# A change to a kernel

A Trainium2 kernel in raw Bass. Each change is traced through the code before it is run; then its result is given, and at the end why.

## The inputs

From the reference program:

~~~python
kernel_name = 'mk_perceiver_d2_seqx_r2_98d705'
~~~

The reference program's inputs, by name, type and shape:

~~~text
x: float32 [4, 128, 512]
ctx_1024: float32 [4, 2048, 512]
mask_1x1xSxS2_bk0: bool [1, 1, 128, 2048]
L0_xattn_Wq: float32 [512, 512]
L0_xattn_bq: float32 [512]
L0_xattn_Wk: float32 [512, 512]
L0_xattn_bk: float32 [512]
L0_xattn_Wv: float32 [512, 512]
L0_xattn_bv: float32 [512]
L0_xattn_Wo: float32 [512, 512]
L0_xattn_bo: float32 [512]
L0_attn_w_attn: float32 [512, 2056]
L0_attn_w_proj: float32 [1024, 512]
L0_attn_ln_w: float32 [64]
L0_ffn_rw1: float32 [512, 2048]
L0_ffn_rb1: float32 [2048]
L0_ffn_rw2: float32 [2048, 8]
L0_ffn_rb2: float32 [8]
L0_ffn_w1: float32 [8, 512, 2048]
L0_ffn_b1: float32 [8, 2048]
L0_ffn_w2: float32 [8, 2048, 512]
L0_ffn_b2: float32 [8, 512]
L1_xattn_Wq: float32 [512, 512]
L1_xattn_bq: float32 [512]
L1_xattn_Wk: float32 [512, 512]
L1_xattn_bk: float32 [512]
L1_xattn_Wv: float32 [512, 512]
L1_xattn_bv: float32 [512]
L1_xattn_Wo: float32 [512, 512]
L1_xattn_bo: float32 [512]
L1_xattn_gamma: float32 [512]
L1_xattn_beta: float32 [512]
L1_attn_ln_w: float32 [512]
L1_attn_ln_b: float32 [512]
L1_attn_tmk: float32 [512]
L1_attn_tmv: float32 [512]
L1_attn_tmr: float32 [512]
L1_attn_decay_w: float32 [512]
L1_attn_Wk: float32 [512, 512]
L1_attn_Wv: float32 [512, 512]
L1_attn_Wr: float32 [512, 512]
L1_attn_Wo: float32 [512, 512]
L1_ffn_router_w: float32 [512, 8]
L1_ffn_router_b: float32 [8]
L1_ffn_we_gate: float32 [8, 512, 512]
L1_ffn_we_up: float32 [8, 512, 512]
L1_ffn_we_down: float32 [8, 512, 512]
~~~

## The kernel

This version passes the check below. Parts that the changes do not touch are left out, as marked.

~~~python
from contextlib import ExitStack
import numpy as np
import concourse.bass as bass
from concourse import mybir
from concourse.alu_op_type import AluOpType as ALU
ACT = mybir.ActivationFunctionType
AX = mybir.AxisListType
F32 = mybir.dt.float32
F32R = mybir.dt.float32r
U8 = mybir.dt.uint8
U32 = mybir.dt.uint32
P = 128
D = 512
C = D // P
NB = 4
TOK = NB * P
# ... lines 17 to 23 left out
NE = 8
# ... lines 25 to 27 left out
class Mem:
# ... lines 29 to 32 left out
    def sb(self, name, shape, dt=F32):
        return self.ctx.enter_context(self.nc.sbuf_tensor(f"{self.stage}_{name}", shape, dt))
    def sem(self, name):
        self.sems.append(self.nc.alloc_semaphore(f"{self.stage}_{name}"))
        return self.sems[-1]
# ... lines 38 to 41 left out
class Steps:
    def __init__(self, engine, sem, turn=0, per_turn=0):
        self.engine, self.sem, self.base, self.n = engine, sem, turn * per_turn, 0
# ... lines 45 to 47 left out
    def mark(self, ins):
        ins.then_inc(self.sem, 1)
        self.n += 1
    def wait(self):
        self.engine.wait_ge(self.sem, self.base + self.n)
# ... lines 53 to 80 left out
def after(engine, sem, n):
    if n > 0:
        engine.wait_ge(sem, n)
def stage_cross(nc, k, name, t, L, x, x_in, mask, norm):
# ... lines 85 to 93 left out
    with ExitStack() as ctx:
# ... lines 95 to 116 left out
        ve, std, rstd = m.sb("ve", [P, NB]), m.sb("std", [P, NB]), m.sb("rstd", [P, NB])
        xn, xT, wqT = pr[:, 0], pr[:, 1], pt
        qf = v[:, 4:8, :]
        wk_raw, wv_raw = woT[:].rearrange("p c n -> p (c n)"), spare[:].rearrange("p c n -> p (c n)")
        sem = m.sem
# ... lines 122 to 124 left out
        var_done, std_done, xn_done, x_turned, xT_done = (sem(s) for s in ("var", "std", "xn_done", "x_turned", "xT_done"))
# ... lines 126 to 133 left out
        ps = k["ps"]
        S, TB, OB, KV = ps[0:4], ps[4:6], ps[6], ps[7]
# ... lines 136 to 143 left out
        with nc.Block() as block:
# ... lines 145 to 205 left out
            def _(pe):
# ... lines 207 to 219 left out
                def project_v(g, n):
# ... lines 221 to 229 left out
                    to = TB[0] if g == 0 else KV
# ... lines 231 to 353 left out
            def _(dve):
# ... lines 355 to 404 left out
                def max_of(u, h):
# ... lines 406 to 412 left out
                    if masked:
                        nc.vector.tensor_tensor_reduce(S[h][:], S[h][:], hidden[:, i * CH:(i + 1) * CH], -1.0, BIG,
                                                       ALU.add, ALU.min, into).then_inc(max_done, 1)
# ... lines 416 to 421 left out
                def keep_output(u):
# ... lines 423 to 429 left out
                    to = acc[:, b % 2, :] if i == 0 else part[:, i % 2, :]
                    dve.wait_ge(o_turned, u + 1)
                    nc.vector.tensor_copy(to[:, o * P:(o + 1) * P], OB[:, P:2 * P]).then_inc(oc_done, 1)
                def fold_max(g):
                    b, i = g // NCH, g % NCH
                    dve.wait_ge(max_done, HPT * C * (g + 1))
                    s.wait()
                    old = nmax[:, b % 2, 0, :] if i == 1 else low_run[:, (i - 1) % 2, :]
                    new, here = low_run[:, i % 2, :], nmax[:, b % 2, i, :]
# ... lines 439 to 441 left out
                    nc.vector.tensor_tensor(gap[:, 1, :], new, here, ALU.subtract).then_inc(gap_done, 1)
# ... lines 443 to 455 left out
                def finish(b):
                    dve.wait_ge(x_ready, NB)
                    dve.wait_ge(out_made, b + 1)
                    if norm:
                        nc.vector.tensor_tensor(y, KV[:], bo_row[:], ALU.add).then_inc(out_read, 1)
                    else:
                        nc.vector.tensor_tensor(x[:, b, :], x[:, b, :], KV[:], ALU.add).then_inc(out_read, 1)
# ... lines 463 to 467 left out
                def normalise_out(b):
# ... lines 469 to 472 left out
                    nc.vector.tensor_tensor(x[:, b, :], x[:, b, :], y, ALU.add).then_inc(done, 1)
# ... lines 474 to 529 left out
            def _(act):
                def split_weights(hi, src, arrived, split):
                    act.wait_ge(arrived, 16)
                    nc.scalar.copy(hi[:], src).then_inc(split, 1)
                def high_part(g, c):
# ... lines 535 to 537 left out
                    nc.scalar.copy(chi[:, g % 2, c, :], raw[:, c, :]).then_inc(chi_done, 1)
                def deviations():
                    act.wait_ge(var_done, 1)
                    nc.scalar.sqrt(std[:], ve[:]).then_inc(std_done, 1)
# ... lines 542 to 544 left out
                def keep_v(g, n):
# ... lines 546 to 548 left out
                    nc.scalar.copy(v[:, at % VR, :], (TB[0] if g == 0 else KV)[:]).then_inc(v_done, 1)
# ... lines 550 to 559 left out
                def keep_turned(u, n):
                    act.wait_ge(p_turned, T4 * u + n + 1)
                    after(act, pv_made, u)
                    nc.scalar.copy(pt[:, n, :], TB[1][:]).then_inc(pt_act, 1)
                def keep_output(u):
                    act.wait_ge(pv_made, u + 1)
                    nc.scalar.copy(oT[:, u % 2, :], OB[:, 0:P]).then_inc(oT_done, 1)
# ... lines 567 to 598 left out
                for u in range(LAST):
# ... lines 600 to 625 left out
                    if norm and u >= PER + 5 and (u - 5) % PER == 0:
                        b = (u - 5) // PER - 1
                        act.wait_ge(yvar, b + 1)
                        nc.scalar.sqrt(std[:, b:b + 1], ve[:, b:b + 1]).then_inc(ystd, 1)
def stage_retention(nc, k, t, x, x_out, slots):
# ... lines 631 to 634 left out
    with ExitStack() as ctx:
# ... lines 636 to 643 left out
        xn = m.sb("xn", [P, NB, D])
        xT = m.sb("xT", [P, NB, C, P])
# ... lines 646 to 662 left out
        ve, std, rstd = m.sb("ve", [P, NB]), m.sb("std", [P, NB]), m.sb("rstd", [P, NB])
        zero = m.sb("zero", [P, 1, D])
        S = {}
        for n in ("zero", "zeroed", "const_in", "wp_in", "filled", "lstep", "fstep", "bstep", "var", "std", "xn", "xturned", "xT", "proj", "proj_read",
# ... lines 667 to 669 left out
            S[n] = m.sem(n)
        w_in = [m.sem(f"w_in{g}") for g in range(NPJ)]
        ps, ps2 = k["ps"], k["ps2"]
        with nc.Block() as block:
# ... lines 674 to 701 left out
            def _(pe):
                def turn_x(b):
                    pe.wait_ge(S["xn"], b + 1)
# ... lines 705 to 707 left out
                def project(b):
                    pe.wait_ge(S["xT"], b + 1)
# ... lines 710 to 744 left out
                def scores(b):
                    pe.wait_ge(S["qk_copied"], 4 * b + 4)
                    after(pe, S["num_read"], 4 * b)
                    pe.wait_ge(S["xT"], NB)
# ... lines 749 to 802 left out
            def _(act):
                def keep_xT(b):
                    act.wait_ge(S["xturned"], b + 1)
                    nc.scalar.copy(xT[:, b].rearrange("p c t -> p (c t)"), ps[b][:]).then_inc(S["xT"], 1)
# ... lines 807 to 823 left out
                def keep_qk(b):
                    for i in range(4):
                        act.wait_ge(S["qk_turned"], 4 * b + i + 1)
                        dst = (qT if i < 2 else kT)[:, (i % 2) * 4:(i % 2 + 1) * 4, :].rearrange("p h t -> p (h t)")
                        nc.scalar.copy(dst, ps[4 + i % 2][:]).then_inc(S["qk_copied"], 1)
# ... lines 829 to 854 left out
                act.wait_ge(S["var"], 1)
                nc.scalar.sqrt(std[:], ve[:]).then_inc(S["std"], 1)
# ... lines 857 to 886 left out
            def _(dve):
                s = Steps(dve, S["lstep"])
                def normalise(b):
                    nc.vector.tensor_scalar(xn[:, b, :], x[:, b, :], mv[:, b, 0:1], rstd[:, b:b + 1],
                                            ALU.subtract, ALU.mult).then_inc(S["xn"], 1)
                def rotate(b):
# ... lines 893 to 906 left out
                    s.wait()
                    after(dve, S["qk_turned"], 4 * b)
                    nc.vector.tensor_tensor(qr[:], qkr[:, 0:QH], qks[:, 0:QH], ALU.add).then_inc(S["rotated"], 1)
                    s.mark(nc.vector.tensor_tensor(kr[:, :, 0, :], qkr[:, QH:ROT], qks[:, QH:ROT], ALU.add))
                    nc.vector.tensor_tensor(kr[:, :, 1, :], qkr[:, QH:ROT], qks[:, QH:ROT], ALU.add).then_inc(S["rotated"], 1)
                    s.wait()
# ... lines 913 to 918 left out
                def weigh(b):
# ... lines 920 to 925 left out
                    s.wait()
# ... lines 927 to 940 left out
                def standardise(b):
# ... lines 942 to 946 left out
                    nc.vector.tensor_scalar(col[:, 2, :], col[:, 4, :], 1.0 / RD, 1e-9, ALU.mult, ALU.add).then_inc(S["yvar"], 1)
# ... lines 948 to 954 left out
                def add_output(b):
                    dve.wait_ge(S["out_made"], b + 1)
                    nc.vector.tensor_tensor(x[:, b, :], x[:, b, :], ps[6][:], ALU.add).then_inc(S["res"], 1)
                for b in range(NB):
                    s.mark(nc.vector.bn_stats(stats[:, b, :], x[:, b, :]))
                s.wait()
                for b in range(NB):
                    s.mark(nc.vector.bn_aggr(mv[:, b, :], stats[:, b, :]))
                s.wait()
                nc.vector.tensor_scalar_add(ve[:], mv[:, :, 1], LN_EPS).then_inc(S["var"], 1)
                dve.wait_ge(S["std"], 1)
# ... lines 966 to 981 left out
def stage_experts(nc, k, name, t, x, x_out, xg, od, layer):
    HT = HID // P if layer == 0 else C
    GR = HT // C
    MORE = (2 * TOK - 1) // P
    NT = NE + MORE
    NG = NT * GR
    RW = 7 if layer == 0 else 4
    first = layer == 0
    LATE = 2
    EARLY = NT - LATE
# ... lines 992 to 1006 left out
    with ExitStack() as ctx:
        m = Mem(nc, ctx, name)
        big = m.sb("big", [P, C * HID] if first else [P, (NT - 1) * D])
        rows_in = big[:, 0:(NT - 1) * D].rearrange("p (i d) -> p i d", i=NT - 1)
# ... lines 1011 to 1015 left out
        xn, xT = m.sb("xn", [P, NB, D]), m.sb("xT", [P, C, TOK])
        xThi, xTlo = m.sb("xThi", [P, 2, C * P], F32R), m.sb("xTlo", [P, 2, C * P], F32R)
        hc, act_h = xT[:, 0:2, :], xT[:, 2:4, :]
        hhi, hlo = m.sb("hhi", [P, 2, C * P], F32R), m.sb("hlo", [P, 2, C * P], F32R)
        def xT_hi(c):
            return (xThi if c < 2 else xTlo)[:, c % 2, :]
        def xT_lo(c):
            return (hhi if c < 2 else hlo)[:, c % 2, :]
        ob = m.sb("ob", [P, 2, D])
        stats, mv = m.sb("stats", [P, NB, 6]), m.sb("mv", [P, NB, 2])
        ve, std, rstd = m.sb("ve", [P, NB]), m.sb("std", [P, NB]), m.sb("rstd", [P, NB])
        if first:
            rw1 = big[:].rearrange("p (g c h) -> p g c h", g=GR, c=C)
            rb1, hr = m.sb("rb1", [P, HT]), m.sb("hr", [P, HT, TOK])
# ... lines 1030 to 1036 stand in the diff
        RT = HT if first else C
        rw2, rw2_wide = m.sb("rw2", [P, RT, NE]), ob[:, 1, 0:RT * HD].rearrange("p (j e) -> p j e", j=RT)
# ... lines 1039 to 1046 stand in the diff
        logit = m.sb("logit", [P, NB, NE])
        best, bidx, bidf = m.sb("best", [P, NB, 8]), m.sb("bidx", [P, NB, 8], U32), m.sb("bidf", [P, NB, 8])
        gap, e2, e1 = m.sb("gap", [P, NB]), m.sb("e2", [P, NB]), m.sb("e1", [P, NB])
        prob = m.sb("prob", [P, NB, 2])
        number, first_slot, more_slot = m.sb("number", [P, NE]), m.sb("first_slot", [P, NE]), m.sb("more_slot", [P, NE])
        full, tile_no = m.sb("full", [P, NE, 3]), m.sb("tile_no", [P, MORE, NE])
        before = m.sb("before", [P, P])
        chosen, taken, seen = m.sb("chosen", [P, NB, 2, NE]), m.sb("taken", [P, NB, NE]), m.sb("seen", [P, NB + 1, NE])
        pair = m.sb("pair", [P, NE])
        over, extra, extra_end = m.sb("over", [P, NE, 3]), m.sb("extra", [P, NE]), m.sb("extra_end", [P, NE])
        extra_at, jump = m.sb("extra_at", [P, NE]), m.sb("jump", [P, NE])
        slot, slot2, slot3 = m.sb("slot", [P, NB, NE]), m.sb("slot2", [P, NB, NE]), m.sb("slot3", [P, NB, NE])
# ... lines 1059 to 1065 stand in the diff
        r1_in = [m.sem(f"r1_in{i}") for i in range(GR)]
        rhi_done, rlo_done = m.sem("rhi"), m.sem("rlo")
        hi_done, lo_done = [m.sem(f"hi{i}") for i in range(KINDS)], [m.sem(f"lo{i}") for i in range(KINDS)]
        x_turned, xhi_done, xlo_done = m.sem("x_turned"), m.sem("xhi"), m.sem("xlo")
        hid_made, up_made, kept, h_turned, silu_done = (m.sem(n) for n in ("hid", "up", "kept", "h_turned", "silu"))
        hhi_done, hlo_done, out_made, out_kept = (m.sem(n) for n in ("hhi", "hlo", "out_made", "out_kept"))
        od_done = [m.sem(f"od{i}") for i in range(2)]
        back_in = [m.sem(f"back{i}") for i in range(NB)]
        RWN = 48 if first else 32
# ... lines 1075 to 1080 stand in the diff
            def _(sp):
                owners = {}
                def load(n):
                    kind, g = stream[n]
# ... lines 1085 to 1087 left out
                    i, r = g // GR, g % GR
                    src = t[names[kind]][i * GR + r] if i < NE else \
                        t[names[kind]][bass.ds(owners[i] * GR + r, 1)].rearrange("o p n -> (o p) n")
                    sp.dma_start(raw[n % RW], src).then_inc(raw_in[n % RW], 16)
                if first:
                    rw1_of = t["L0_ffn_rw1"].rearrange("p c (g h) -> p g c h", g=GR)
                    sp.dma_start(rw1[:, 0], rw1_of[:, 0]).then_inc(r1_in[0], 16)
                    sp.dma_start(rb1[:], t["L0_ffn_rb1"]).then_inc(s_["rw_in"], 16)
                    sp.dma_start(rw1[:, 1], rw1_of[:, 1]).then_inc(r1_in[1], 16)
                    sp.dma_start(rw2[:], t["L0_ffn_rw2"]).then_inc(s_["rw_in"], 16)
                    sp.dma_start(rb2[:], t["L0_ffn_rb2"].partition_broadcast(P)).then_inc(s_["rw_in"], 16)
# ... lines 1099 to 1102 left out
                    sp.dma_start(b1[:], t["L0_ffn_b1"]).then_inc(s_["b_in"], 16)
                    sp.dma_start(b2[:], t["L0_ffn_b2"]).then_inc(s_["b_in"], 16)
                    load(2)
                    sp.wait_ge(s_["logits_made"], 1)
                else:
                    sp.dma_start(rw2[:], t["L1_ffn_router_w"]).then_inc(s_["rw_in"], 16)
                    sp.dma_start(rb2[:], t["L1_ffn_router_b"].partition_broadcast(P)).then_inc(s_["rw_in"], 16)
# ... lines 1110 to 1113 left out
                def load_rows(i):
                    a, b = CHUNK[i]
                    sp.dma_start(rows_in[:, a - 1:b - 1, :], xg[a * P:b * P, :].rearrange("(i p) d -> p i d", p=P)).then_inc(xg_in[i], 16)
                def load_owners():
                    sp.wait_ge(s_["owners"], 1)
                    for i in range(MORE):
                        owners[NE + i] = sp.value_load(owner_i[0:1, i:i + 1], min_val=0, max_val=NE - 1)
                        if first:
                            sp.dma_start(b1_more[:, i, :], t["L0_ffn_b1"][:, bass.ds(owners[NE + i] * HT, HT)]).then_inc(s_["b1_more"], 16)
                sp.wait_ge(s_["scattered"], 16 * 2 * NB)
                load_rows(0)
                for n in range(ahead, len(stream)):
# ... lines 1126 to 1131 stand in the diff
                    load(n)
                if x_out is not None:
                    for b in range(NB):
# ... lines 1135 to 1138 left out
            def _(pool):
# ... lines 1140 to 1143 left out
                for to, pattern, base in ((number[:], [[1, NE]], 0), (first_slot[:], [[P, NE]], 0),
                                          (more_slot[:], [[-P, NE]], (NE - 1) * P), (full[:], [[0, NE], [P, 3]], P),
                                          (tile_no[:], [[1, MORE], [0, NE]], 0), (in_tile[:], [[1, P]], 0),
                                          (in_late[:], [[P, LATE], [1, P]], EARLY * P)):
                    nc.gpsimd.iota(to, pattern=pattern, base=base, channel_multiplier=0,
                                   allow_small_or_imprecise_dtypes=True).then_inc(s_["cut"], 1)
                pool.wait_ge(s_["filled"], 1)
                pool.wait_ge(s_["rw_in"], RWN)
                nc.gpsimd.tensor_copy(rw2_wide[:, :, 0:NE], rw2[:]).then_inc(s_["wide"], 1)
                pool.wait_ge(s_["slots"], 1)
# ... lines 1154 to 1169 stand in the diff
                    nc.gpsimd.indirect_dma_start(out=back[:, i, :], out_offset=None, in_=od[0:EARLY * P, :],
                                                 in_offset=bass.IndirectOffsetOnAxis(ap=back_i[:, i:i + 1], axis=0)) \
                        .then_inc(back_in[i // 2], 16)
            @block.tensor
            def _(pe):
                idle_products(pe, k, ps[3], 14)
                for c in range(C):
                    pe.wait_ge(s_["xn"], NB)
                    if c >= 2:
                        pe.wait_ge(s_["xT"], c - 1)
                    for b in range(NB):
                        last = pe.transpose(ps[4 + c % 2][:, b * P:(b + 1) * P], xn[:, b, c * P:(c + 1) * P], k["ident"][:])
                    last.then_inc(s_["turned"], 1)
                def hidden(j):
# ... lines 1184 to 1191 left out
                    last.then_inc(s_["h_made"], 1)
                def to_logits(rows, g, n):
                    if first:
                        pe.wait_ge(s_["h_read"], C * (g + 1))
# ... lines 1196 to 1199 left out
                pe.wait_ge(s_["xT"], C)
                if first:
                    for j in range(HT):
                        hidden(j)
                        if j == 2 * C - 1:
                            pe.wait_ge(s_["wide"], 1)
# ... lines 1206 to 1208 left out
                else:
                    pe.wait_ge(s_["wide"], 1)
                    last = to_logits(xT, 0, 1)
                last.then_inc(s_["logits_made"], 1)
                pe.wait_ge(s_["folds"], 1)
# ... lines 1214 to 1225 left out
                def place_first():
                    pe.wait_ge(s_["here"], NB)
                    for c in range(C):
                        for b in range(NB):
                            last = pe.matmul(XB[:, c * P:(c + 1) * P], xn[:, b, c * P:(c + 1) * P], here[:, b, :],
                                             start=(b == 0), stop=(b == NB - 1))
                    last.then_inc(x_turned, 1)
                def turn_weights():
                    pe.wait_ge(s_["we"], 1)
                    pe.wait_ge(s_["late_kept"], LATE)
                    for b in range(NB):
# ... lines 1237 to 1246 stand in the diff
                    if first:
                        pe.wait_ge(s_["b_in"], 32)
                        pe.wait_ge(s_["weT"], 1)
                    for b in range(NB):
                        if first:
                            pe.matmul(ps[b][:], weT[:, b * P:(b + 1) * P], b2[:], start=True, stop=False)
# ... lines 1253 to 1259 stand in the diff
                    for c, (a, b) in enumerate(CHUNK):
                        if i == a:
                            pe.wait_ge(xg_in[c], 16)
                    after(pe, xlo_done, i)
                    for c in range(C):
                        last = pe.transpose(XB[:, c * P:(c + 1) * P], rows_in[:, i - 1, c * P:(c + 1) * P], k["ident"][:])
                    last.then_inc(x_turned, 1)
                def expand(bank, kind, g):
                    i = g // GR
                    pe.wait_ge(lo_done[kind], g + 1)
                    pe.wait_ge(xlo_done, i + 1)
                    for c in range(C):
                        last = three_products(pe, bank[:], xThi[:, i % 2, c * P:(c + 1) * P], xTlo[:, i % 2, c * P:(c + 1) * P],
# ... lines 1273 to 1275 left out
                def turn_h(g):
                    pe.wait_ge(kept, g + 1)
                    if first:
# ... lines 1279 to 1281 left out
                    to = TB[g % 2] if first else TB[0]
                    for r in range(C):
                        last = pe.transpose(to[:, r * P:(r + 1) * P], hc[:, g % 2, r * P:(r + 1) * P], k["ident"][:])
                    last.then_inc(h_turned, 1)
                def contract(g):
                    i, j = g // GR, g % GR
                    pe.wait_ge(lo_done[KINDS - 1], g + 1)
# ... lines 1289 to 1300 stand in the diff
                            after(pe, kept, g - 1)
                            expand(HB[g % 2], 0, g).then_inc(hid_made, 1)
                        if 1 <= g <= NG:
                            turn_h(g - 1)
                        if g % GR == 2 and g // GR + 1 < NT:
# ... lines 1306 to 1315 stand in the diff
                            after(pe, silu_done, g)
                            expand(GB, 0, g).then_inc(hid_made, 1)
                        if g >= 1:
                            turn_h(g - 1)
                        if g + 1 < NT:
                            turn_x(g + 1)
                        if g < NG:
                            after(pe, kept, g)
# ... lines 1324 to 1331 stand in the diff
                def high(kind, g):
                    n = place[kind, g]
                    act.wait_ge(raw_in[n % RW], 16 * (n // RW + 1))
                    used = (hid_made, out_made) if first else (hid_made, up_made, out_made)
                    after(act, used[kind], g - 1)
                    nc.scalar.copy(whi[kind][:, g % 2, :], raw[n % RW]).then_inc(hi_done[kind], 1)
                def high_x(i):
                    act.wait_ge(x_turned, i + 1)
                    if first:
                        after(act, hid_made, GR * (i - 1))
                    else:
                        after(act, up_made, i - 1)
# ... lines 1344 to 1350 stand in the diff
                act.wait_ge(s_["var"], 1)
                nc.scalar.sqrt(std[:], ve[:]).then_inc(s_["std"], 1)
                def high_router(g):
                    act.wait_ge(r1_in[g], 16)
                    after(act, s_["h_made"], C * (g - 1))
                    nc.scalar.copy(whi[1][:, g % 2, :].rearrange("p (c h) -> p c h", c=C), rw1[:, g]).then_inc(rhi_done, 1)
                if first:
                    high_router(0)
                    for c in range(C):
                        act.wait_ge(s_["turned"], c + 1)
                        nc.scalar.copy(xT_hi(c), ps[4 + c % 2][:]).then_inc(s_["xThi"], 1)
                    high_router(1)
                    act.wait_ge(s_["rw_in"], RWN)
                    for j in range(HT):
                        act.wait_ge(s_["h_made"], j + 1)
                        nc.scalar.activation(hr[:, j, :], ps[4 + j % 2][:], ACT.Silu, bias=rb1[:, j:j + 1]) \
                            .then_inc(s_["h_read"], 1)
# ... lines 1368 to 1378 left out
                if first:
                    act.wait_ge(s_["b_in"], 32)
                    for g in range(NG + 2):
                        if g < NG:
                            act.wait_ge(hid_made, g + 1)
                            after(act, h_turned, g - 1)
                            nc.scalar.copy(hc[:, g % 2, :], HB[g % 2][:]).then_inc(kept, 1)
                        if 1 <= g <= NG:
# ... lines 1387 to 1389 left out
                            if j == NE * GR:
                                act.wait_ge(s_["b1_more"], 16 * MORE)
                            i, q = j // GR, (j % GR) * C
# ... lines 1393 to 1398 left out
                        if g + 2 < NG:
                            high(0, g + 2)
                        if g % GR == 2 and g // GR + 1 < NT:
# ... lines 1402 to 1409 stand in the diff
                    for g in range(NG + 1):
                        if g < NG:
                            act.wait_ge(hid_made, g + 1)
                            after(act, kept, g - 1)
                            nc.scalar.activation(act_h[:, g % 2, :], GB[:], ACT.Silu).then_inc(silu_done, 1)
                        if g >= 1:
                            act.wait_ge(h_turned, g)
                            after(act, out_made, g - 2)
                            nc.scalar.copy(hhi[:, (g - 1) % 2, :], TB[0][:]).then_inc(hhi_done, 1)
# ... lines 1419 to 1426 left out
                        if g >= 1:
                            act.wait_ge(out_made, g)
                            after(act, od_done[(g - 1) % 2], 16 * ((g - 1) // 2))
# ... lines 1430 to 1437 stand in the diff
                for b in range(NB):
                    s.mark(nc.vector.bn_stats(stats[:, b, :], x[:, b, :]))
                s.wait()
                for b in range(NB):
                    s.mark(nc.vector.bn_aggr(mv[:, b, :], stats[:, b, :]))
                s.wait()
                nc.vector.tensor_scalar_add(ve[:], mv[:, :, 1], LN_EPS).then_inc(s_["var"], 1)
                dve.wait_ge(s_["std"], 1)
                s.then(nc.vector.reciprocal(rstd[:], std[:]))
                for b in range(NB):
                    nc.vector.tensor_scalar(xn[:, b, :], x[:, b, :], mv[:, b, 0:1], rstd[:, b:b + 1],
                                            ALU.subtract, ALU.mult).then_inc(s_["xn"], 1)
# ... lines 1450 to 1456 left out
                for c in range(C):
                    if first:
                        dve.wait_ge(s_["xThi"], c + 1)
                        nc.vector.tensor_tensor(xT_lo(c), ps[4 + c % 2][:], f32(xT_hi(c)), ALU.subtract).then_inc(s_["xT"], 1)
                    else:
                        dve.wait_ge(s_["turned"], c + 1)
                        nc.vector.tensor_copy(xT[:, c, :], ps[4 + c % 2][:]).then_inc(s_["xT"], 1)
                def low(kind, g):
                    n = place[kind, g]
                    dve.wait_ge(hi_done[kind], g + 1)
                    nc.vector.tensor_tensor(wlo[kind][:, g % 2, :], raw[n % RW], f32(whi[kind][:, g % 2, :]), ALU.subtract).then_inc(lo_done[kind], 1)
# ... lines 1468 to 1473 left out
                nc.vector.tensor_reduce(fold[:], k["ident"][:].rearrange("p (g e) -> p e g", g=C)[:, 0:NE, :], AX.X, ALU.add) \
                    .then_inc(s_["folds"], 1)
                dve.wait_ge(s_["rw_in"], RWN)
                dve.wait_ge(s_["logits_made"], 1)
# ... lines 1478 to 1483 left out
                s.wait()
# ... lines 1485 to 1487 left out
                s.wait()
# ... lines 1489 to 1492 left out
                nc.vector.tensor_tensor(taken[:], chosen[:, :, 0, :], chosen[:, :, 1, :], ALU.add).then_inc(s_["taken"], 1)
# ... lines 1494 to 1497 left out
                nc.vector.tensor_tensor(seen[:, 3, :], seen[:, 2, :], taken[:, 2, :], ALU.add).then_inc(s_["seen"], 1)
                nc.vector.tensor_tensor(seen[:, 4, :], seen[:, 2, :], pair[:], ALU.add).then_inc(s_["seen"], 1)
# ... lines 1500 to 1514 left out
                nc.vector.tensor_copy(slot_i[:], slot_f[:].rearrange("p b k -> p (b k)")).then_inc(s_["slots"], 1)
                for b in range(NB):
                    s.mark(nc.vector.tensor_scalar(here[:, b, :], in_tile[:], slot_f[:, b, 0:1], None, ALU.is_equal))
                s.wait()
                for b in range(NB):
                    nc.vector.scalar_tensor_tensor(out=here[:, b, :], in0=in_tile[:], scalar=slot_f[:, b, 1:2], in1=here[:, b, :],
                                                   op0=ALU.is_equal, op1=ALU.add).then_inc(s_["here"], 1)
# ... lines 1522 to 1526 left out
                s.then(nc.vector.reciprocal(prob[:, :, 0], e1[:]))
                s.then(nc.vector.tensor_tensor(prob[:, :, 1], e2[:], prob[:, :, 0], ALU.mult))
                def weigh_pairs():
                    if first:
                        s.then(nc.vector.tensor_tensor(we2[:], chosen[:], prob[:].unsqueeze(3).to_broadcast([P, NB, 2, NE]), ALU.mult))
                        nc.vector.tensor_tensor(we[:], we2[:, :, 0, :], we2[:, :, 1, :], ALU.add).then_inc(s_["we"], 1)
                    s.then(nc.vector.tensor_scalar(kept_f[:], slot_f[:], float(EARLY * P), None, ALU.is_lt))
                    s.mark(nc.vector.tensor_tensor(kept_prob[:], kept_f[:], prob[:], ALU.mult))
                    s.then(nc.vector.tensor_tensor(back_f[:], kept_f[:], slot_f[:], ALU.mult))
                    nc.vector.tensor_copy(back_i[:], back_f[:].rearrange("p b k -> p (b k)")).then_inc(s_["probs"], 1)
# ... lines 1537 to 1542 stand in the diff
                    last = nc.vector.tensor_tensor(xTlo[:, i % 2, :], XB[:], f32(xThi[:, i % 2, :]), ALU.subtract)
                    last.then_inc(xlo_done, 1)
                def keep_out(i):
                    dve.wait_ge(out_made, GR * (i + 1))
                    after(dve, od_done[i % 2], 16 * (i // 2))
                    nc.vector.tensor_copy(ob[:, i % 2, :], OB[i % 2][:]).then_inc(out_kept, 1)
                def add_back(b):
                    dve.wait_ge(back_in[b], 32)
# ... lines 1551 to 1567 stand in the diff
                        if 1 <= g <= NG:
                            j = g - 1
                            dve.wait_ge(silu_done, j + 1)
# ... lines 1571 to 1575 left out
                        if g + 2 < NG:
                            low(0, g + 2)
                        if 1 <= g < NG:
                            low(1, g)
                        if g >= 2 and (g - 2) % GR == GR - 1:
# ... lines 1581 to 1588 stand in the diff
                                .then_inc(hlo_done, 1)
                        if g + 1 < NT:
                            low_x(g + 1)
                        if g + 1 < NG:
                            low(0, g + 1)
# ... lines 1594 to 1598 left out
                        if g + 1 < NG:
                            low(1, g + 1)
                        if g < NG:
                            low(2, g)
                for b in range(NB):
                    add_back(b)
                    dve.wait_ge(s_["y_made"], b + 1)
                    nc.vector.tensor_tensor(x[:, b, :], x[:, b, :], ps[b][:], ALU.add).then_inc(s_["out"], 1)
def stage_rwkv(nc, k, t, x, x_out):
    KINDS = 3
    with ExitStack() as ctx:
# ... lines 1610 to 1623 left out
        ve, std, rstd = m.sb("ve", [P, 2, NB]), m.sb("std", [P, 2, NB]), m.sb("rstd", [P, 2, NB])
# ... lines 1625 to 1627 left out
        s_ = {n: m.sem(n) for n in ("c_in", "dstep", "var", "std", "zn", "turned", "zT", "decay", "rise", "blend", "hi", "lo",
                                    "whi", "wlo", "v_made", "vT", "k_made", "kv", "state", "shi", "slo", "r_made", "r", "o_made",
                                    "rate", "done", "stored")}
        w_in = [m.sem(f"w_in{i}") for i in range(KINDS + 1)]
        ps = k["ps"]
        with nc.Block() as block:
# ... lines 1634 to 1653 left out
            def _(pe):
# ... lines 1655 to 1657 left out
                for b in range(NB):
                    pe.wait_ge(s_["zn"], b + 1)
                    for c in range(C):
                        last = pe.transpose(ps[c][:, b * P:(b + 1) * P], zn[:, b, c * P:(c + 1) * P], k["ident"][:])
                        if b == NB - 1:
                            last.then_inc(s_["turned"], 1)
# ... lines 1664 to 1688 left out
            def _(act):
                def high_weights(i):
                    act.wait_ge(w_in[i], 16)
                    nc.scalar.copy(whi[i][:], raw[:, i % 2]).then_inc(s_["whi"], 1)
                def high(i, c):
                    act.wait_ge(s_["blend"], C * i + c + 1)
                    nc.scalar.copy(hi[i][:, c], blend[:, c % 2]).then_inc(s_["hi"], 1)
                act.wait_ge(s_["var"], 1)
                nc.scalar.sqrt(std[:], ve[:]).then_inc(s_["std"], 1)
# ... lines 1698 to 1701 left out
                for c in range(C):
                    act.wait_ge(s_["turned"], c + 1)
# ... lines 1704 to 1711 left out
                for o in range(C):
                    act.wait_ge(s_["v_made"], o + 1)
                    nc.scalar.copy(vT[:, o, :], ps[4 + o][:]).then_inc(s_["vT"], 1)
# ... lines 1715 to 1717 left out
                for b in range(NB):
                    act.wait_ge(s_["state"], C * (b + 1))
                    nc.scalar.copy(shi[:, :, b, :], state[:, :, b, :]).then_inc(s_["shi"], 1)
# ... lines 1721 to 1723 left out
            def _(dve):
                s = Steps(dve, s_["dstep"])
# ... lines 1726 to 1728 left out
                def mix(i, c):
                    dve.wait_ge(s_["rise"], c + 1)
                    after(dve, s_["lo"], C * i + c - 1)
                    nc.vector.scalar_tensor_tensor(out=blend[:, c % 2], in0=rise[:, c], scalar=cols[:, mix_col[i], c:c + 1],
                                                   in1=zT[:, c, :, 0:P], op0=ALU.mult, op1=ALU.add).then_inc(s_["blend"], 1)
                def low(i, c):
                    dve.wait_ge(s_["hi"], C * i + c + 1)
                    nc.vector.tensor_tensor(lo[i][:, c], blend[:, c % 2], f32(hi[i][:, c]), ALU.subtract).then_inc(s_["lo"], 1)
                for b in range(NB):
                    s.mark(nc.vector.bn_stats(stats[:, b, :], x[:, b, :]))
                s.wait()
                for b in range(NB):
                    s.mark(nc.vector.bn_aggr(mv[:, b, :], stats[:, b, :]))
                s.wait()
                s.mark(nc.vector.tensor_scalar_add(ve[:, 0, :], mv[:, :, 1], LN_EPS))
                nc.vector.tensor_scalar(ve[:, 1, :], mv[:, :, 1], 1.0 + LN_EPS, LN_EPS * LN_EPS, ALU.mult, ALU.add) \
                    .then_inc(s_["var"], 1)
                s.wait()
                dve.wait_ge(s_["std"], 1)
# ... lines 1748 to 1781 left out
                s.wait()
                for b in range(NB):
                    s.mark(nc.vector.tensor_tensor(x[:, b, :], x[:, b, :], z[:, b, :], ALU.add))
                for b in range(NB):
# ... lines 1786 to 1788 left out
                    nc.vector.tensor_tensor(x[:, b, :], x[:, b, :], r[:, b, :], ALU.add).then_inc(s_["done"], 1)
def build(nc, t, out, stages=99):
# ... lines 1791 to 1794 left out
    with ExitStack() as ctx:
        k = {
            "ident": ctx.enter_context(nc.sbuf_tensor("ident", [P, P], F32)),
            "ones": ctx.enter_context(nc.sbuf_tensor("ones", [P, P], F32)),
# ... lines 1799 to 1871 left out
~~~

## The check

Each version is built for the chip and then run in the instruction-level simulator with its race detector on. The run must end, and the outputs must be finite and agree with the reference within bounds. A version can fail by a data race, a semaphore race, a deadlock, NaN or inf, wrong values, a read of memory that it has not written, or a refusal by the build. The simulator fills memory that was never written with NaN and refuses most reads of bytes that still belong to an earlier tile. The race detector takes semaphore waits and drains, with what follows from them, as order. Queue order serves between TensorE's matmuls and transposes, except in the row-tile case below; on another engine it does not order a compute instruction's write after an earlier compute instruction's read, whatever the distance. It also counts as data races, when nothing orders them, two engines on one PSUM bank and 32-partition quadrant, reads included; two matmuls from different row tiles of one tiling mode into one bank and quadrant; and two Pool instructions in which different Q7 cores both read or both write the same 16 partitions, the cores being counted from each operand's start partition. A wait on an engine's compute instruction covers its earlier compute instructions. Most reads of SBUF or PSUM bytes last written under another tensor's name are refused, padding included.

## Change 1, to the kernel above

~~~diff
--- before.py
+++ after.py
@@ -1030,7 +1030,7 @@
             late_raw = hr[:].rearrange("p (i c) h -> p i (c h)", c=C)
             raw = [own_raw[:, i, :] for i in range(own)] + [late_raw[:, i, :] for i in range(RW - own)]
             b1, b1_more = m.sb("b1", [P, NE * HT]), m.sb("b1_more", [P, MORE, HT])
-            b2, weT = m.sb("b2", [NE, D]), rows_in[0:NE, 8, :]
+            b2, weT = m.sb("b2", [NE, D]), xn[0:NE, 3, :]
             we2, we = m.sb("we2", [P, NB, 2, NE]), m.sb("we", [P, NB, NE])
         else:
             raw = [own_raw[:, i, :] for i in range(own)]
@@ -1039,8 +1039,8 @@
         rb2, fold = m.sb("rb2", [P, NE]), m.sb("fold", [P, NE])
         part = ob[:, 0, :]
         here = xT[:, 3, :].rearrange("p (b t) -> p b t", b=NB)
-        late_of = xn[:, 0:LATE, :]
-        late_2nd = xn[:, LATE:2 * LATE, :]
+        late_of, late_2nd = rows_in[:, 9:9 + LATE, :], rows_in[:, 9 + LATE:9 + 2 * LATE, :]
+        late_T = xn[:, 0:LATE, :]
         in_tile, in_late = m.sb("in_tile", [P, P]), m.sb("in_late", [P, LATE, P])
         kept_f, back_f, back_i = m.sb("kept_f", [P, NB, 2]), m.sb("back_f", [P, NB, 2]), m.sb("back_i", [P, NB * 2], U32)
         kept_prob = m.sb("kept_prob", [P, NB, 2])
@@ -1059,7 +1059,7 @@
         slot_of, slot_f, slot_i = m.sb("slot_of", [P, NB, 2, NE]), m.sb("slot_f", [P, NB, 2]), m.sb("slot_i", [P, NB * 2], U32)
         owner, owner_f, owner_i = m.sb("owner", [P, MORE, NE]), m.sb("owner_f", [P, MORE]), m.sb("owner_i", [P, MORE], U32)
         raw_in = [m.sem(f"raw{i}") for i in range(RW)]
-        s_ = {n: m.sem(n) for n in ("rw_in", "b_in", "wide", "folds", "xThi", "here", "late_parts", "late_made", "probs", "late_turned", "late_kept", "dstep", "var", "std", "xn", "turned", "xT", "h_made", "h_read", "logits_made",
+        s_ = {n: m.sem(n) for n in ("rw_in", "b_in", "wide", "folds", "xThi", "here", "late_made", "probs", "late_turned", "late_kept", "dstep", "var", "std", "xn", "turned", "xT", "h_made", "h_read", "logits_made",
                                     "logits_kept", "logits", "gap", "e2", "filled", "cut", "taken", "seen", "ranked", "slots", "owners", "scattered",
                                     "we", "we_turned", "weT", "y_made", "y_added", "b1_more", "out", "stored")}
         xg_in = [m.sem(f"xg{i}") for i in range(3)]
@@ -1075,6 +1075,7 @@
         CHUNK = ((1, 3), (3, 7), (7, NT))
         ps = k["ps"]
         HB, TB, OB, XB = ps[0:2], ps[2:4], ps[4:6], ps[6]
+        LB = (ps[7], ps[5] if first else ps[3])
         GB, UB = ps[0], ps[1]
         with nc.Block() as block:
             @block.sync
@@ -1126,6 +1127,7 @@
                     if n == ahead + 3:
                         load_rows(1)
                     if n == ahead + 9:
+                        sp.wait_ge(s_["late_turned"], LATE)
                         load_rows(2)
                     if n == ahead + 12:
                         load_owners()
@@ -1154,16 +1156,7 @@
                 for i in range(2 * NB):
                     nc.gpsimd.indirect_dma_start(out=xg, out_offset=bass.IndirectOffsetOnAxis(ap=slot_i[:, i:i + 1], axis=0),
                                                  in_=xn[:, i // 2, :], in_offset=None).then_inc(s_["scattered"], 16)
-                pool.wait_ge(s_["scattered"], 16 * 2 * NB)
-                pool.wait_ge(x_turned, 1)
                 pool.wait_ge(s_["probs"], 1)
-                for l in range(LATE):
-                    for b in range(NB):
-                        for i, to in enumerate((late_of, late_2nd)):
-                            nc.gpsimd.tensor_scalar(to[:, l, b * P:(b + 1) * P], in_late[:, l, :], slot_f[:, b, i:i + 1],
-                                                    prob[:, b, i:i + 1], ALU.is_equal, ALU.mult).then_inc(s_["late_parts"], 1)
-                pool.wait_ge(s_["late_parts"], 2 * NB * LATE)
-                nc.gpsimd.tensor_tensor(late_of, late_of, late_2nd, ALU.add).then_inc(s_["late_made"], 1)
                 pool.wait_ge(od_done[0], 16 * ((EARLY + 1) // 2))
                 pool.wait_ge(od_done[1], 16 * (EARLY // 2))
                 for i in range(2 * NB):
@@ -1237,10 +1230,9 @@
                         last = pe.transpose(ps[7][0:NE, b * P:(b + 1) * P], we[:, b, :], k["ident"][:])
                     last.then_inc(s_["we_turned"], 1)
                 def turn_late(l):
-                    pe.wait_ge(s_["late_made"], 1)
-                    after(pe, s_["late_kept"], l)
+                    pe.wait_ge(s_["late_made"], l + 1)
                     for b in range(NB):
-                        last = pe.transpose(ps[7][:, b * P:(b + 1) * P], late_of[:, l, b * P:(b + 1) * P], k["ident"][:])
+                        last = pe.transpose(LB[l][:, b * P:(b + 1) * P], late_of[:, l, b * P:(b + 1) * P], k["ident"][:])
                     last.then_inc(s_["late_turned"], 1)
                 def join_late():
                     pe.wait_ge(s_["late_kept"], LATE)
@@ -1253,7 +1245,7 @@
                         for l in range(LATE):
                             if b == 0:
                                 pe.wait_ge(out_kept, EARLY + l + 1)
-                            last = pe.matmul(ps[b][:], late_2nd[:, l, b * P:(b + 1) * P], ob[:, (EARLY + l) % 2, :],
+                            last = pe.matmul(ps[b][:], late_T[:, l, b * P:(b + 1) * P], ob[:, (EARLY + l) % 2, :],
                                              start=(l == 0 and not first), stop=(l == LATE - 1))
                         last.then_inc(s_["y_made"], 1)
                 def turn_x(i):
@@ -1289,12 +1281,16 @@
                     pe.wait_ge(hlo_done, g + 1)
                     if j == 0:
                         after(pe, out_kept, i - 1)
+                        if i == 1:
+                            pe.wait_ge(s_["late_kept"], LATE)
                     for r in range(C):
                         last = three_products(pe, OB[i % 2][:], hhi[:, g % 2, r * P:(r + 1) * P], hlo[:, g % 2, r * P:(r + 1) * P],
                                               whi[KINDS - 1][:, g % 2, r * D:(r + 1) * D], wlo[KINDS - 1][:, g % 2, r * D:(r + 1) * D],
                                               j == 0 and r == 0, j == GR - 1 and r == C - 1)
                     last.then_inc(out_made, 1)
                 place_first()
+                for l in range(LATE):
+                    turn_late(l)
                 if first:
                     for g in range(NG + 2):
                         if g < NG:
@@ -1306,10 +1302,8 @@
                             turn_x(g // GR + 1)
                         if g >= 2:
                             contract(g - 2)
-                        if g == 10 * GR + 2:
+                        if g == GR - 1:
                             turn_weights()
-                        if g in (2 * GR, 3 * GR):
-                            turn_late(g // GR - 2)
                 else:
                     for g in range(NG + 1):
                         if g < NG:
@@ -1324,8 +1318,6 @@
                             expand(UB, 1, g).then_inc(up_made, 1)
                         if g >= 1:
                             contract(g - 1)
-                        if g in (3, 4):
-                            turn_late(g - 3)
                 join_late()
             @block.scalar
             def _(act):
@@ -1344,7 +1336,9 @@
                     nc.scalar.copy(xThi[:, i % 2, :], XB[:]).then_inc(xhi_done, 1)
                 def keep_late(l):
                     act.wait_ge(s_["late_turned"], l + 1)
-                    nc.scalar.copy(late_2nd[:, l, :], ps[7][:]).then_inc(s_["late_kept"], 1)
+                    act.wait_ge(s_["scattered"], 16 * 2 * NB)
+                    act.wait_ge(x_turned, 1)
+                    nc.scalar.copy(late_T[:, l, :], LB[l][:]).then_inc(s_["late_kept"], 1)
                 def store(i):
                     act.wait_ge(out_kept, i + 1)
                     act.dma_start(od[i * P:(i + 1) * P, :], ob[:, i % 2, :]).then_inc(od_done[i % 2], 16)
@@ -1402,8 +1396,9 @@
                             high_x(g // GR + 1)
                         if 1 <= g < NG:
                             high(1, g)
-                        if g in (2 * GR + 1, 3 * GR + 1):
-                            keep_late(g // GR - 2)
+                        if g == 1:
+                            for l in range(LATE):
+                                keep_late(l)
                         if g >= 3 and (g - 3) % GR == GR - 1 and (g - 3) // GR < EARLY:
                             store((g - 3) // GR)
                 else:
@@ -1430,8 +1425,9 @@
                             nc.scalar.copy(ob[:, (g - 1) % 2, :], OB[(g - 1) % 2][:]).then_inc(out_kept, 1)
                         if 1 <= g <= EARLY:
                             store(g - 1)
-                        if g in (3, 4):
-                            keep_late(g - 3)
+                        if g == 1:
+                            for l in range(LATE):
+                                keep_late(l)
             @block.vector
             def _(dve):
                 s = Steps(dve, s_["dstep"])
@@ -1537,6 +1533,8 @@
                 def keep_weights():
                     if first:
                         dve.wait_ge(s_["we_turned"], 1)
+                        dve.wait_ge(s_["scattered"], 16 * 2 * NB)
+                        dve.wait_ge(x_turned, 1)
                         nc.vector.tensor_copy(weT, ps[7][0:NE, :]).then_inc(s_["weT"], 1)
                 def low_x(i):
                     dve.wait_ge(xhi_done, i + 1)
@@ -1551,17 +1549,24 @@
                     for i in range(2):
                         s.then(nc.vector.scalar_tensor_tensor(out=x[:, b, :], in0=back[:, 2 * b + i, :], scalar=kept_prob[:, b, i:i + 1],
                                                               in1=x[:, b, :], op0=ALU.mult, op1=ALU.add))
-                if first:
-                    low(1, 0)
-                else:
+                def late_tiles():
+                    for l in range(LATE):
+                        for b in range(NB):
+                            for i, to in enumerate((late_of, late_2nd)):
+                                s.mark(nc.vector.tensor_scalar(to[:, l, b * P:(b + 1) * P], in_late[:, l, :], slot_f[:, b, i:i + 1],
+                                                               prob[:, b, i:i + 1], ALU.is_equal, ALU.mult))
+                        s.wait()
+                        nc.vector.tensor_tensor(late_of[:, l, :], late_of[:, l, :], late_2nd[:, l, :], ALU.add) \
+                            .then_inc(s_["late_made"], 1)
+                weigh_pairs()
+                late_tiles()
+                if not first:
                     low(0, 0)
-                    low(1, 0)
                 low_x(0)
+                low(1, 0)
                 if first:
                     for g in range(NG + 2):
-                        if g == 1:
-                            weigh_pairs()
-                        if g == 10 * GR + 4:
+                        if g == GR + 1:
                             keep_weights()
                         if g % GR == 2 and g // GR + 1 < NT:
                             low_x(g // GR + 1)
@@ -1581,8 +1586,6 @@
                             keep_out((g - 2) // GR)
                 else:
                     for g in range(NG + 1):
-                        if g == 1:
-                            weigh_pairs()
                         if g >= 1:
                             dve.wait_ge(hhi_done, g)
                             nc.vector.tensor_tensor(hlo[:, (g - 1) % 2, :], TB[0][:], f32(hhi[:, (g - 1) % 2, :]), ALU.subtract) \
~~~

### Trace

1. The diff, hunk by hunk.
- `weT` moves from `rows_in` slot 8 to `xn[0:NE, 3, :]`.
- `late_of`/`late_2nd` move from `xn` to `rows_in` slots 9-10 and 11-12. `late_T` is new at `xn[:, 0:2, :]`.
- Semaphore `late_parts` goes.
- `LB = (ps[7], ps[5] or ps[3])` is new.
- SP waits `late_turned` 2 before `load_rows(2)`.
- Pool loses the late-tile arithmetic and its waits on `scattered`, `x_turned` and `late_parts`.
- `turn_late(l)` waits `late_made` l+1 and writes `LB[l]`. `join_late` reads `late_T`. `contract` waits `late_kept` 2 at tile 1.
- Both `turn_late` calls follow `place_first`. `turn_weights` moves to g = GR-1.
- ACT `keep_late` waits `scattered` 128 and `x_turned` 1, and both calls run at g = 1.
- DVE `keep_weights` gets the same two waits and moves to g = GR+1.
- DVE gains `late_tiles`; `weigh_pairs` moves before the loops; `low(1, 0)` follows `low_x(0)`.

2. Sizes. `MORE = 1023 // 128 = 7`, NT = 15, EARLY = 13. `rows_in` has 14 slots, 0 to 13. Slots 9..12 fit. CHUNK 2 is (7, 15), so `load_rows(2)` writes slots 6..13; chunks 0 and 1 write 0..5. Only `load_rows(2)` meets the late buffers. `g % GR == 2` in the first layer needs GR of at least 3; `C*HID` must hold 7168 floats, and HID = 2048 (GR = 4) fits that and is used below. In the other layer HT = C and GR = 1.

3. Are slots 9..12 free when DVE writes them in the first layer? They overlay `rw1`. ACT reads `rw1` in `high_router`, and DVE makes the router's low parts. PE's `hidden` products consume both, then PE signals `logits_made`. DVE executes `dve.wait_ge(s_["logits_made"], 1)` before `late_tiles`, so those reads are over. In the second layer `big` belongs to the rows alone on the printed lines.

4. Can `load_rows(2)` overwrite the late tiles too soon? DVE marks eight `tensor_scalar` per l, executes `s.wait()`, then adds in place and increments `late_made`. PE waits for l+1, transposes `late_of[:, l]` and increments `late_turned`. SP waits for 2. This covers PE's reads and, through `late_made`, DVE's reads of `late_2nd`. All 512 columns of each tile are written (four blocks of 128), so nothing unwritten is transposed.

5. DVE now reads `in_late`, which Pool's seventh iota writes. How far DVE waits on `cut` is in left-out lines. Another chain exists: Pool's later `tensor_copy(rw2_wide...)` increments `wide`; PE waits `wide` in both layers before `logits_made`; DVE waits `logits_made`. A wait on an engine's compute instruction covers its earlier compute instructions, so the iota is ordered.

6. The scalars. `prob[:, :, 0]` and `prob[:, :, 1]` come through `s.then`, which must complete its instruction because `back_i` is computed right after `s.then(back_f)` without another wait. `slot_f` was already used as a scalar for `here`. Both pointer scalars are fp32 `m.sb` tiles, sharing a dtype as the Trainium skill's page on DVE scalar operands requires. The add for l = 0 and the products for l = 1 touch different slots.

7. `xn` overwrites. Readers are the eight scatter DMAs, the opening transposes and `place_first`. `keep_late` waits `scattered` at 16*8 = 128, the full total, so no partial count can pass it. It also waits `x_turned` 1, raised by the last matmul of `place_first`; the opening transposes precede that in PE order. `keep_weights` has the same waits before writing `weT`. `late_T` (slots 0, 1) and `weT` (slot 3) are disjoint. `weT` stays on partitions 0..7, matching `b2`.

8. PSUM bank ps[7]. Earlier readers on DVE are covered by `late_made`. `turn_late(0)` writes it, ACT copies it, and `turn_weights` waits `late_kept` 2 before writing. DVE reads it after `we_turned`. Each pair of engines is ordered.

9. Bank ps[5] in the first layer. ACT read it for the Silu of `hidden`; `to_logits` waits `h_read` C*(g+1) before `logits_made`, which leads to `late_made`. So `turn_late(1)` follows those reads. Is its next writer early? OB[1] is first written by `contract` with i = 1, j = 0, and that waits `late_kept` 2. Tile 0 uses ps[4]. In the second layer the bank is ps[3]: `turn_h` uses only `TB[0]` = ps[2], and `join_late` begins with `late_kept` 2.

10. Deadlock, first layer. DVE's `weigh_pairs` and `late_tiles` wait only on its own step semaphore. PE: `place_first` waits `here` 4, then `late_made` 1 and 2. DVE goes on to `low_x(0)`, fed by ACT after `x_turned` 1. PE g = 0 and 1 expand; ACT at g = 1 sees `hid_made` 2, `high(0, 3)` needs `hid_made` 2, and `high(1, 1)` needs no positive `out_made`. `keep_late` then needs only signals already on their way. PE at g = 3 waits `late_kept`, and at g = 6 `contract(4)` does. DVE at g = 5 waits `we_turned` from PE g = 3; PE to g = 3 needs `low(0, 3)` from DVE g = 1 and `hlo` of groups 0 and 1, both before DVE g = 5. No cycle.

11. Second layer. ACT at g = 1 waits `out_made` 1, which PE raises by `contract(0)` at its own g = 1. ACT then does `keep_late`. PE's `contract(1)` is at g = 2. No cycle. `low(1, 0)` after `low_x(0)` does not hold `expand(0, 0)`, since that uses kind 0, already split.

12. SP at `ahead + 9` waits `late_turned`. Does that signal need a later load? It depends on `here`, `late_made` and the router work, whose loads were issued before the loop. It does not.

13. Removed Pool waits. Pool still waits `probs` 1, placed after `back_i`, then `od_done` 16*7 and 16*6: stores 0, 2..12 and 1, 3..11. Those stores, tile 0's apart, follow out tiles whose rows were loaded after `scattered` 128, and the PE work of all of them follows `place_first`, so the gathers keep the order. Where `back` lies is left out; the gathers come after tile 12 as before. Every `late_T` and `weT` byte sits in `xn`, which cannot hold eight rows of 512.

14. Values. `late_T` is the transpose of the same weighted selection, and `join_late` pairs index l with out tile 13+l, unchanged. `late_made` is raised only by DVE in order and `late_turned` only by PE, so no wait can be met by a different increment.

15. Weighing. No fault was found. The riskiest new access is the borrowed ps[5], closed by `pe.wait_ge(s_["late_kept"], LATE)` at i = 1; next is `rows_in` 9..12, closed by SP's wait on `late_turned`. The remaining doubt is in left-out lines that may use those banks or slots. The forecast is a pass.

Verdict before the run: it passes the check (chance of passing: 87 in 100).

### Result

The version passed the check. It also gave the right result on a Trainium2 chip.

## Why change 1 passed

A near version failed with a data race:

~~~text
PsumBankConflict: PSUM bank conflict (core 0): PE WRITE(wide1) and the earlier Activation READ(wide1) both use PSUM bank 3, partitions 0-31, and nothing orders them: the earlier instruction is Activation instruction #809 and engine PE is only synchronized with Activation instructions through #801.
Prior Instruction I-13294 : ACT TensorCopy wait:S[moe0_x_turned]>=1 out=[dt.float32@moe0_xn_set+512:[[2048, 128], [1, 512]]] in=[dt.float32@wide1_set+512:[[1024, 128], [1, 512]]]  update:S[moe0_late_kept]++1
[cut]
~~~

From that version to this one:

~~~diff
--- before.py
+++ after.py
@@ -1076,5 +1076,5 @@
         ps = k["ps"]
         HB, TB, OB, XB = ps[0:2], ps[2:4], ps[4:6], ps[6]
-        LB = (ps[7], ps[3])
+        LB = (ps[7], ps[5] if first else ps[3])
         GB, UB = ps[0], ps[1]
         with nc.Block() as block:
@@ -1282,4 +1282,6 @@
                     if j == 0:
                         after(pe, out_kept, i - 1)
+                        if i == 1:
+                            pe.wait_ge(s_["late_kept"], LATE)
                     for r in range(C):
                         last = three_products(pe, OB[i % 2][:], hhi[:, g % 2, r * P:(r + 1) * P], hlo[:, g % 2, r * P:(r + 1) * P],
~~~

The weak point is the PSUM bank lent to the second late tile. ACT copies it out in `nc.scalar.copy(late_T[:, l, :], LB[l][:])`, and PE must not write that bank before the copy ends.

The near version used `LB = (ps[7], ps[3])` in both layers. Its message names a moe0 ACT copy that writes `xn` at offset 512, which is `late_T` with l = 1, and reads bank 3. In the first layer `TB = ps[2:4]`, and `turn_h(g)` writes `TB[g % 2]`. The PE write is likely `turn_h(1)`, whose one printed wait is for `kept` 2; further lines of its first-layer branch are left out. ACT raises that with its `hc` copy at g = 1, before it runs `keep_late` in the same trip, so PE was ordered only against earlier ACT work.

Here the first layer lends `ps[5]`. Its next PE writer is `contract` with i = 1, now held by `pe.wait_ge(s_["late_kept"], LATE)`. Before the loan, the Silu reads of the bank precede `logits_made`, and so `late_made`. The second layer keeps `ps[3]`, where `turn_h` uses only `TB[0]`, which is `ps[2]`.

The deciding rule is the check's: two engines on one bank and quadrant need an order. The Trainium skill's PSUM page also makes such an overlap a hardware error. Dropping the new wait while keeping `ps[5]` was not run.

The trace in hindsight. The forecast was right. Step 9 decided it: it asked who writes `ps[5]` next and closed it with the `late_kept` wait. It noted that the second layer's `turn_h` stays on `ps[2]`, but did not say that first-layer `turn_h` alternates onto `ps[3]`, the fault of the near version. It also left out the DVE reads of `ps[5]` in the `xT_lo` subtraction, which `late_made` covers too. Step 2 took HID = 2048 as a guess, so the trips in step 10 rest on GR = 4. Step 6 inferred what `s.then` does, step 3 relied on unprinted router lines, and step 13 left the place of `back` open. The simulator pass settles these doubts for the check.

To carry over. When a PSUM bank is borrowed for a transpose that another engine copies out, find in each layer variant the next TensorE write to that bank, alternating indices such as `TB[g % 2]` included, and check that it is ordered after that copy, by the copy's own semaphore or a signal that follows the copy, rather than only after an earlier signal from the same engine.
